# A change to a kernel

A Trainium2 kernel in raw Bass. Each change is traced through the code before it is run; then its result is given, and at the end why.

## The inputs

The reference program's inputs, by name, type and shape:

~~~text
L0_attn_a_hidden_states: float32 [4, 512, 128]
L0_attn_a_Wq: float32 [128, 128]
L0_attn_a_Wk: float32 [128, 128]
L0_attn_a_Wv: float32 [128, 128]
L0_attn_a_Wo: float32 [128, 128]
L0_attn_a_norm_w: float32 [16]
L0_attn_b_W_Q: float32 [128, 128]
L0_attn_b_W_K: float32 [128, 128]
L0_attn_b_W_V: float32 [128, 128]
L0_ffn_Wqkv: float32 [6, 128, 3072]
L0_ffn_q_scale: float32 [6, 64]
L0_ffn_k_scale: float32 [6, 64]
L0_ffn_Wo: float32 [6, 1024, 128]
L0_ffn_ln_g: float32 [6, 128]
L0_ffn_ln_b: float32 [6, 128]
L0_ffn_W1: float32 [6, 128, 682]
L0_ffn_b1: float32 [6, 682]
L0_ffn_W2: float32 [6, 341, 128]
L0_ffn_b2: float32 [6, 128]
~~~

## The kernel

This version passes the check below. Parts that the changes do not touch are left out, as marked.

~~~python
LOG = {}
import numpy as np
def build_hybrid(nc, x_in, tabs, wa, wb, wf, out):
    import math
    from contextlib import ExitStack
    import concourse.bass as bass
    from concourse import mybir
    F32, BF16 = mybir.dt.float32, mybir.dt.bfloat16
    ALU, ACT, AX = mybir.AluOpType, mybir.ActivationFunctionType, mybir.AxisListType
    C = 128
    B, N = 4, 512
    TOK = B * N
    DEPTH, HEADS, DH, WIN = 6, 16, 64, 32
    HQ = 4
    QUADS = HEADS // HQ
    TILES = N // 128
    FF = 341
    FFC = [128, 128, FF - 256]
    EPS = 1e-5
    AH, AD = 8, 16
    LN2 = math.log(2.0)
    ctx = ExitStack()
    with ctx:
        def sb(name, shape, dt=F32, scope=ctx):
            return scope.enter_context(nc.sbuf_tensor(name, shape, dt))
        def sem(name, scope=ctx):
            return scope.enter_context(nc.semaphore(name))
        class Signal:
            def __init__(self, name, per=1, count=1, ahead=0):
                self.sem, self.per, self.count, self.ahead = sem(name), per, count, ahead
        class Steps:
            def __init__(self, eng, step, used=((1, 0),)):
                self.eng, self.step = eng, step
                self.known = {} if isinstance(step, int) else {(m, c): eng.snap(step * m + c) for m, c in used}
            def count(self, sig, at=0):
                key = (sig.count * sig.per, (at + 1 + sig.ahead - sig.count) * sig.per)
                if isinstance(self.step, int):
                    assert self.step * key[0] + key[1] > 0
                    return self.step * key[0] + key[1]
                if key not in self.known:
                    LOG.setdefault(str(self.eng.engine), set()).add(key)
                    self.known[key] = self.eng.snap(self.step * key[0] + key[1])
                return self.known[key]
        ps = ctx.enter_context(nc.psum_tensor("ps", [128, 8, 512], F32))
        xT = sb("xT", [C, TOK])
        zT = sb("zT", [C, TOK])
# ... lines 47 to 50 left out
        def stage_a():
            scope = ExitStack()
            with scope:
                def t(name, shape):
                    return sb("a_" + name, shape, scope=scope)
# ... lines 56 to 62 left out
                S = {n: Signal("a_" + n) for n in (
# ... lines 64 to 69 left out
                def _(sp):
                    parts = [(xT[:, :], x_in), (mean_w[:, :], tabs["mean_w"]), (ident[:, :], tabs["ident"]),
                             (wq[:, :], wa["wq"]), (wk[:, :], wa["wk"]), (wv[:, :], wa["wv"]), (wo[:, :], wa["wo"]),
                             (headmask[:, :], tabs["headmask"]), (blockmask[:, :], tabs["blockmask"]),
                             (causal[:, :], tabs["causal"]), (nw[:, :], wa["nw"])]
                    sp.sem_inc(S["z"].sem, 1)
                    for dst, src in parts:
                        sp.dma_start(dst, src).then_inc(loaded, 16)
                    n_loaded[0] += 16 * len(parts)
                @block.tensor
                def _(pe):
                    pe.wait_ge(loaded, 16 * 11)
                    with pe.Fori(0, B) as b:
                        with pe.Fori(0, TILES) as i:
# ... lines 84 to 88 left out
                            nc.tensor.matmul(ps[:, 1, 0:128], mean_w[:, :], sq[:, :], start=True, stop=True).then_inc(S["var"].sem, 1)
                            pe.wait_ge(S["xn"].sem, now.count(S["xn"]))
                            nc.tensor.matmul(ps[:, 2, 0:128], wq[:, :], xn[:, :], start=True, stop=True)
                            nc.tensor.matmul(ps[:, 2, 128:256], wk[:, :], xn[:, :], start=True, stop=True)
                            nc.tensor.matmul(ps[:, 2, 256:384], xn[:, :], wv[:, :], start=True, stop=True)
                            nc.tensor.matmul(ps[:, 2, 384:512], xn[:, :], wk[:, :], start=True, stop=True).then_inc(S["prj"].sem, 1)
                            pe.wait_ge(S["prj_sb"].sem, now.count(S["prj_sb"]))
                            pe.wait_ge(S["kz"].sem, now.count(S["kz"]))
# ... lines 97 to 113 left out
                            pe.wait_ge(S["x"].sem, now.count(S["x"]))
                            nc.tensor.matmul(ps[:, 0, 0:128], mean_w[:, :], xT[:, cols], start=True, stop=True).then_inc(S["mean2"].sem, 1)
                            pe.wait_ge(S["sq2"].sem, now.count(S["sq2"]))
                            nc.tensor.matmul(ps[:, 1, 0:128], mean_w[:, :], sq[:, :], start=True, stop=True).then_inc(S["var2"].sem, 1)
                @block.scalar
                def _(act):
                    act.preload_act_table_set("natural_log_exp_and_others")
                    with act.Fori(0, B * TILES) as n:
# ... lines 122 to 124 left out
                        act.wait_ge(S["var"].sem, now.count(S["var"]))
                        nc.scalar.activation(rstd[:, :], ps[:, 1, 0:128], ACT.Ln, bias=EPS).then_inc(S["lnv"].sem, 1)
                        act.wait_ge(S["lnv"].sem, now.count(S["lnv"]))
                        nc.scalar.activation(rstd[:, :], rstd[:, :], ACT.Exp, scale=-0.5).then_inc(S["rstd"].sem, 1)
                        act.wait_ge(S["prj"].sem, now.count(S["prj"]))
                        nc.scalar.activation(prj[:, :], ps[:, 2, :], ACT.Copy).then_inc(S["prj_sb"].sem, 1)
# ... lines 131 to 142 left out
                        act.wait_ge(S["var2"].sem, now.count(S["var2"]))
                        nc.scalar.activation(rstd[:, :], ps[:, 1, 0:128], ACT.Ln, bias=EPS).then_inc(S["lnv2"].sem, 1)
                        act.wait_ge(S["lnv2"].sem, now.count(S["lnv2"]))
                        nc.scalar.activation(rstd[:, :], rstd[:, :], ACT.Exp, scale=-0.5).then_inc(S["rstd2"].sem, 1)
                @block.vector
                def _(dve):
                    dve.wait_ge(loaded, 16 * 11)
                    reset = sem("a_reset", scope)
                    with dve.Fori(0, B) as b:
# ... lines 152 to 154 left out
                        with dve.Fori(0, TILES) as i:
# ... lines 156 to 160 left out
                            dve.wait_ge(S["mean"].sem, now.count(S["mean"]))
                            nc.vector.tensor_tensor(xc[:, :], xT[:, cols], ps[:, 0, 0:128], ALU.subtract).then_inc(S["xc"].sem, 1)
                            dve.wait_ge(S["rstd"].sem, now.count(S["rstd"]))
                            nc.vector.tensor_tensor(xn[:, :], xc[:, :], rstd[:, :], ALU.mult).then_inc(S["xn"].sem, 1)
                            dve.wait_ge(S["prj_sb"].sem, now.count(S["prj_sb"]))
                            nc.vector.tensor_tensor_scan(zc[:, :], prj[:, 128:256], prj[:, 128:256], carry[:, :], ALU.add, ALU.bypass).then_inc(S["zc"].sem, 1)
                            nc.vector.tensor_tensor(kz[:, :, :], prj[:, 128:256].unsqueeze(1).broadcast_to([C, AH, 128]),
                                                    headmask[:, :].unsqueeze(2).broadcast_to([C, AH, 128]), ALU.mult).then_inc(S["kz"].sem, 1)
                            dve.wait_ge(S["zc"].sem, now.count(S["zc"]))
                            nc.vector.tensor_copy(carry[:, :], zc[:, 127:128]).then_inc(S["carry"].sem, 1)
                            nc.vector.tensor_tensor(qz[:, :], prj[:, 0:128], zc[:, :], ALU.mult).then_inc(S["qz"].sem, 1)
                            dve.wait_ge(S["s"].sem, now.count(S["s"]))
                            nc.vector.tensor_tensor(st[:, :, :], ps[:, 3:5, :].rearrange("p a (h q) -> p (a h) q", q=128),
                                                    causal[:, :].unsqueeze(1).broadcast_to([128, AH, 128]), ALU.mult).then_inc(S["st"].sem, 1)
                            dve.wait_ge(S["den1"].sem, now.count(S["den1"]))
                            nc.vector.tensor_scalar_max(den[:, :], den[:, :], 1.0).then_inc(S["denmax"].sem, 1)
                            nc.vector.tensor_tensor(upd[:, :], ps[:, 6, 0:128], blockmask[:, :], ALU.mult).then_inc(S["upd"].sem, 1)
                            dve.wait_ge(S["upd"].sem, now.count(S["upd"]))
                            dve.wait_ge(S["o"].sem, now.count(S["o"]))
                            nc.vector.tensor_tensor(state[:, :], state[:, :], upd[:, :], ALU.add).then_inc(S["state"].sem, 1)
                            dve.wait_ge(S["denmax"].sem, now.count(S["denmax"]))
                            nc.vector.reciprocal(den[:, :], den[:, :]).then_inc(S["rden"].sem, 1)
                            dve.wait_ge(S["rden"].sem, now.count(S["rden"]))
                            nc.vector.tensor_tensor(o[:, :].rearrange("p (h d) -> p h d", d=AD), ps[:, 5, 0:128].rearrange("p (h d) -> p h d", d=AD),
                                                    den[:, :].unsqueeze(2).broadcast_to([128, AH, AD]), ALU.mult).then_inc(S["on"].sem, 1)
                            dve.wait_ge(S["osq"].sem, now.count(S["osq"]))
                            nc.vector.tensor_reduce(ss[:, :], osq[:, :].rearrange("p (h d) -> p h d", d=AD), AX.X, ALU.add).then_inc(S["ss"].sem, 1)
                            dve.wait_ge(S["rr"].sem, now.count(S["rr"]))
                            nc.vector.tensor_tensor(o[:, :].rearrange("p (h d) -> p h d", d=AD), o[:, :].rearrange("p (h d) -> p h d", d=AD),
                                                    ss[:, :].unsqueeze(2).broadcast_to([128, AH, AD]), ALU.mult).then_inc(S["on2"].sem, 1)
                            dve.wait_ge(S["on2"].sem, now.count(S["on2"]))
                            nc.vector.tensor_tensor(o[:, :].rearrange("p (h d) -> p h d", d=AD), o[:, :].rearrange("p (h d) -> p h d", d=AD),
                                                    nw[:, :].unsqueeze(1).broadcast_to([128, AH, AD]), ALU.mult).then_inc(S["on3"].sem, 1)
                            dve.wait_ge(S["y"].sem, now.count(S["y"]))
                            nc.vector.tensor_tensor(xT[:, cols], xT[:, cols], ps[:, 7, 128:256], ALU.add).then_inc(S["x"].sem, 1)
                            dve.wait_ge(S["mean2"].sem, now.count(S["mean2"]))
                            nc.vector.tensor_tensor(xc[:, :], xT[:, cols], ps[:, 0, 0:128], ALU.subtract).then_inc(S["xc2"].sem, 1)
                            dve.wait_ge(S["rstd2"].sem, now.count(S["rstd2"]))
                            dve.wait_ge(S["state"].sem, now.count(S["state"]))
                            dve.wait_ge(S["carry"].sem, now.count(S["carry"]))
                            nc.vector.tensor_tensor(zT[:, cols], xc[:, :], rstd[:, :], ALU.mult).then_inc(S["z"].sem, 1)
        PAD = WIN
        NORM_FLOOR_INV = 1e12
        PRE = 24
        STEPS = DEPTH * B
        NJ = 3
        NO, SS, FB = (3, 4), (5, 6), 7
        def per_quad(name, per=1, ahead=0):
            return Signal(name, per, QUADS, ahead)
        ORDER = ([("qk", 0, i) for i in range(4)] + [("qk", 1, i) for i in range(4)] + [("v", 0, i) for i in range(TILES)]
# ... lines 211 to 229 left out
        wo_ready, fs_done = Signal("wo_ready"), Signal("fs_done", 2)
        F = {n: Signal("f_" + n) for n in ("x1", "mean", "xc", "sq", "var", "lnv", "rstd", "xn", "xa", "w2")}
        x2 = Signal("x2", 1, 1, 4)
        gate_ready, val_ready = Signal("gate_ready", 1, 3), Signal("val_ready", 1, 3)
        gate_done, val_done = Signal("gate_done", 1, 3), Signal("val_done", 1, 3, ahead=3)
        w_qkv = [Signal(f"w_qkv{g}", 32) for g in range(QUADS)]
        w_out, w_ff = Signal("w_out", 16), Signal("w_ff", 64)
        GRANTED = [xs_done, *qk_read, n_ready, rope_q, rope_k, s_ready, s_sub, p_tr, t_dma, *o_ready, *o_read, x2, val_done]
        SP_USES = [(1, -1), (1, 1), (1, 3), (2, -1), (2, 0), *((4, c) for c in range(-3, 2))]
        PE_USES = [(1, -1), (1, 2), *((2, c) for c in range(-2, 1)), (3, -5), (3, -4), (3, -3), (3, 0), *((4, c) for c in range(-4, 2)),
                   (32, 0), (64, -64), (64, -32), *((256, 64 * c) for c in range(-4, 1))]
        ACT_USES = [(1, -1), (2, -1), (2, 0), (3, -5), (3, -4), (3, -3), *((4, c) for c in range(-3, 2))]
        POOL_USES = [*((4, c) for c in range(-4, 1)), *((16, c) for c in range(-12, 1, 4))]
        DVE_USES = [(1, -1), (3, -5), (3, -4), (3, -3), *((4, c) for c in range(-4, 2)), *((8, c) for c in range(-6, 1, 2)),
                    *((256, 64 * c) for c in range(-4, 0))]
        def stage_ffn(phase):
            scope = ExitStack()
            with scope:
                def t(name, shape, dt=F32):
                    return sb(f"f{phase}_" + name, shape, dt, scope=scope)
# ... lines 250 to 266 left out
                N_CONST, N_ZERO = 7 * 16, 5
                block = scope.enter_context(nc.Block())
                L0, FIRST = phase * DEPTH, phase * STEPS
                def bank(*which):
                    return ps[:, ORDER.index(which) % NJ, :]
                def window(tile, i):
                    return 128 * tile + WIN * i
                def steps_of(eng, step):
                    step(FIRST, False, True)
                    with eng.Fori(FIRST + 1, FIRST + STEPS) as s:
                        step(s, True, True)
                    step(FIRST + STEPS, True, False)
                @block.sync
                def _(sp):
# ... lines 281 to 283 left out
                    def load_qkv(at):
                        for g in range(QUADS):
                            sp.dma_start(wqkv[:, g], wf["wqkv"][bass.ds(at, 1), :, g].rearrange("l c q n -> (l c) q n")).then_inc(w_qkv[g].sem, 16)
                            sp.dma_start(pa[:, g], wf["pa"][bass.ds(at, 1)].rearrange("l c n -> (l c) n")).then_inc(w_qkv[g].sem, 16)
                    def load_out(at):
                        sp.dma_start(wout[:, :, :], wf["wout"][bass.ds(at, 1)].rearrange("l (k p) n -> p (l k) n", p=128)).then_inc(w_out.sem, 16)
                    def load_ff(at):
                        sp.dma_start(w1[:, :], wf["w1"][bass.ds(at, 1)].rearrange("l c n -> (l c) n")).then_inc(w_ff.sem, 16)
                        sp.dma_start(w2[:, 0:2, :], wf["w2"][bass.ds(at, 1), 0:256].rearrange("l (k p) n -> p (l k) n", p=128)).then_inc(w_ff.sem, 16)
                        sp.dma_start(w2[0:FFC[2], 2, :], wf["w2"][bass.ds(at, 1), 256:FF].rearrange("l p n -> (l p) n")).then_inc(w_ff.sem, 16)
                        sp.dma_start(pf[:, :], wf["pf"][bass.ds(at, 1)].rearrange("l c n -> (l c) n")).then_inc(w_ff.sem, 16)
                    sp.wait_ge(zeroed, N_ZERO)
                    sp.dma_start(xs[0:64, :], zT[0:64, 0:N]).then_inc(xs_first, 16)
                    sp.dma_start(xs[64:128, 1:N], zT[64:128, 0:N - 1]).then_inc(xs_first, 16)
                    load_qkv(0)
                    for dst, src in ((ones[:, :], tabs["headsum"]), (tan2[:, :, :], tabs["tan2"]), (cos2[:, :, :], tabs["cos2"]),
# ... lines 300 to 304 left out
                    def step(s, prev, cur, new_layer=None):
# ... lines 306 to 310 left out
                        for k in range(QUADS):
# ... lines 312 to 318 left out
                            if k == 3 and cur:
                                sp.wait_ge(x2.sem, now.count(x2, -3))
                                sp.wait_ge(qk_ready[3].sem, now.count(qk_ready[3], 3))
                                sp.dma_start(xs[0:64, :], zT[0:64, bass.ds(next_col, N)]).then_inc(xs_done.sem, 16)
                                sp.dma_start(xs[64:128, 1:N], zT[64:128, bass.ds(next_col, N - 1)]).then_inc(xs_done.sem, 16)
                            if k == 3 and new_layer is not None:
                                sp.wait_ge(wo_ready.sem, now.count(wo_ready, -1))
                                load_out(new_layer)
                            if cur:
# ... lines 328 to 342 left out
                    def later_sequences(first):
                        with sp.Fori(1, B) as b:
                            step(first + b, True, True)
# ... lines 346 to 352 left out
                def _(pe):
                    def step(s, prev, cur):
# ... lines 355 to 357 left out
                        def bank_free(*which):
# ... lines 359 to 369 left out
                            elif kind == "gate":
                                pe.wait_ge(gate_done.sem, now.count(gate_done, i + 3 * (at - 1)))
                            else:
                                pe.wait_ge(val_done.sem, now.count(val_done, i + 3 * (at - 1)))
                        def project(g):
                            pe.wait_ge(w_qkv[g].sem, layer.count(w_qkv[g]))
                            for i in range(4):
                                bank_free("qk", g, i)
                                nc.tensor.matmul(bank("qk", g, i), wqkv[:, g, i, :], xs[:, :], start=True, stop=True).then_inc(qk_ready[i].sem, 1)
                        def project_v(i):
                            pe.wait_ge(w_qkv[2 * i + 1].sem, layer.count(w_qkv[2 * i + 1]))
                            for tile in range(TILES):
                                bank_free("v", i, tile)
                                nc.tensor.matmul(bank("v", i, tile), xs[:, 128 * tile:128 * tile + 128], wqkv[:, 2 * i:2 * i + 2, 4:6, :],
                                                 start=True, stop=True).then_inc(v_ready[tile].sem, 1)
                        def norms(g):
                            pe.wait_ge(sq_sum.sem, now.count(sq_sum, g))
                            for i in range(2):
                                pe.wait_ge(o_read[i].sem, now.count(o_read[i], g - 3))
                            for i in range(2):
                                last = nc.tensor.matmul(ps[:, NO[i], :], ones[:, :], sq[:, 2 * i, :], start=True, stop=True)
                            last.then_inc(n_ready.sem, 1)
                        def scores(g):
                            pe.wait_ge(s_sub.sem, now.count(s_sub, g - 1))
                            for j in range(2):
                                last = nc.tensor.matmul(ps[:, SS[j], :], identb[:, :], mask[:, j, :], start=True, stop=False, skip_group_check=True)
                            pe.wait_ge(rope_q.sem, now.count(rope_q, g))
                            pe.wait_ge(k_dma.sem, now.count(k_dma, g))
                            for tile in range(TILES):
                                for i in range(4):
                                    w0 = window(tile, i)
                                    rows = slice(32 * i, 32 * i + 32)
                                    for a in range(2):
                                        last = nc.tensor.matmul(ps[rows, SS[tile // 2], 256 * (tile % 2):256 * (tile % 2) + 256],
                                                                ab[:, g % 2, a, w0:w0 + WIN], kb[:, a, :, w0:w0 + 2 * WIN],
                                                                start=False, stop=a == 1, skip_group_check=True, tile_position=(0, 32 * i))
                            last.then_inc(s_ready.sem, 1)
                        def values(g):
                            at = g + 2 if cur else -1
                            pe.wait_ge(n_log.sem, now.count(n_log, at))
                            if not cur and g == -1:
                                for i in range(2):
                                    pe.wait_ge(o_read[i].sem, now.count(o_read[i], g - 1))
                            pe.wait_ge(vs_dma.sem, now.count(vs_dma, g // 2))
                            pe.wait_ge(t_dma.sem, now.count(t_dma, g))
                            for pair in range(2):
                                for tile in range(TILES):
                                    for h in (2 * pair, 2 * pair + 1):
                                        rows = slice(64 * (h % 2), 64 * (h % 2) + 64)
                                        for blk, val in ((0, vs), (1, v)):
                                            c0 = ((tile * HQ + h) * 2 + blk) * WIN
                                            d0 = 256 * (g % QUADS) + 64 * h
                                            last = nc.tensor.matmul(ps[rows, NO[pair], 128 * tile:128 * tile + 128],
                                                                    val[:, tile, d0:d0 + 64], tb[:, :, c0:c0 + WIN],
                                                                    start=blk == 0, stop=blk == 1, tile_position=(0, 64 * (h % 2)))
                                last.then_inc(o_ready[pair].sem, 1)
                        f = ps[:, FB, :]
                        def project_out(g):
                            if g == 0:
                                pe.wait_ge(x2.sem, now.count(x2, -2))
                                pe.wait_ge(w_out.sem, before.count(w_out))
                            for i in range(2):
                                pe.wait_ge(o_read[i].sem, now.count(o_read[i], g - QUADS))
                                last = nc.tensor.matmul(f, wout[:, 2 * g + i, :], ot[:, 2 * g + i, :], start=g + i == 0, stop=g + i == QUADS)
                            if g == QUADS - 1:
                                last.then_inc(wo_ready.sem, 1)
                        def hidden(kind, first, ready):
                            for j in range(3):
                                m = FFC[j]
                                bank_free(kind, -1, j)
                                nc.tensor.matmul(bank(kind, -1, j)[0:m], w1[:, first + 128 * j:first + 128 * j + m], fn[:, :],
                                                 start=True, stop=True).then_inc(ready.sem, 1)
                        if cur:
                            if not prev:
                                pe.wait_ge(xs_first, 32)
                            pe.wait_ge(xs_done.sem, now.count(xs_done, -1))
                            project(0)
                        if prev:
                            scores(-1)
                        if cur:
                            norms(0)
                        if prev:
                            project_out(0)
                            project_out(1)
                            values(-2)
                        if cur:
                            project(1)
                            scores(0)
                            norms(1)
                            project_v(0)
                        if prev:
                            project_out(2)
                            values(-1)
                        if cur:
                            project(2)
                        if prev:
                            project_out(3)
                        if cur:
                            scores(1)
                        if prev:
                            pe.wait_ge(fs_done.sem, now.count(fs_done, -1))
                            nc.tensor.matmul(f, mean_w[:, :], fs[:, :], start=True, stop=True).then_inc(F["mean"].sem, 1)
                        if cur:
                            norms(2)
                            project_v(1)
                        if prev:
                            pe.wait_ge(F["sq"].sem, now.count(F["sq"], -1))
                            nc.tensor.matmul(f, mean_w[:, :], fq[:, :], start=True, stop=True).then_inc(F["var"].sem, 1)
                        if cur:
                            values(0)
                        if prev:
                            pe.wait_ge(w_ff.sem, before.count(w_ff))
                            pe.wait_ge(F["xa"].sem, now.count(F["xa"], -1))
                            hidden("gate", FF, gate_ready)
                        if cur:
                            project(3)
                            scores(2)
                            norms(3)
                        if prev:
                            hidden("val", 0, val_ready)
                        if cur:
                            values(1)
                        if prev:
                            pe.wait_ge(val_done.sem, now.count(val_done, 2 - 3))
                            for j in range(3):
                                m = FFC[j]
# ... lines 496 to 504 left out
                def _(act):
                    def step(s, prev, cur):
                        now = Steps(act, s + 1, ACT_USES)
                        def evacuate(g):
                            act.wait_ge(n_ready.sem, now.count(n_ready, g - 1))
                            act.wait_ge(s_ready.sem, now.count(s_ready, g - 2))
                            for i in range(4):
                                act.wait_ge(qk_ready[i].sem, now.count(qk_ready[i], g))
                                nc.scalar.activation(sq[:, i, :], bank("qk", g, i), ACT.Square).then_inc(sq_done.sem, 1)
                                nc.scalar.activation(ab[:, g % 2, i, :], bank("qk", g, i), ACT.Identity, scale=pa[:, g, i:i + 1]).then_inc(qk_read[i].sem, 1)
                        def evacuate_v(i):
                            act.wait_ge(o_ready[1].sem, now.count(o_ready[1], 2 * i + 1 - QUADS))
                            for tile in range(TILES):
                                act.wait_ge(v_ready[tile].sem, now.count(v_ready[tile], i))
                                nc.scalar.activation(v[:, tile, 512 * i:512 * i + 512], bank("v", i, tile), ACT.Copy).then_inc(v_read[tile].sem, 1)
                        def inverse_norms(g):
                            act.wait_ge(rope_q.sem, now.count(rope_q, g - 1))
                            act.wait_ge(rope_k.sem, now.count(rope_k, g - 1))
                            act.wait_ge(n_ready.sem, now.count(n_ready, g))
                            nc.scalar.activation(rn[:, :, :], ps[:, 3:5, :], ACT.Ln, scale=2.0 ** PRE).then_inc(n_log.sem, 1)
                            act.wait_ge(n_log.sem, now.count(n_log, g))
                            nc.scalar.activation(rn[:, :, :], rn[:, :, :], ACT.Exp, scale=-0.5).then_inc(n_inv.sem, 1)
                        def exponentials(g):
                            act.wait_ge(s_sub.sem, now.count(s_sub, g))
                            nc.scalar.activation(p[:, g % 2, :], p[:, g % 2, :], ACT.Exp).then_inc(p_exp.sem, 1)
                        def evacuate_out(g):
                            for pair in range(2):
                                act.wait_ge(o_ready[pair].sem, now.count(o_ready[pair], g))
                                nc.scalar.activation(ot[:, 2 * (g % QUADS) + pair, :], ps[:, NO[pair], :], ACT.Copy).then_inc(o_read[pair].sem, 1)
                        if cur:
                            evacuate(0)
                            inverse_norms(0)
                        if prev:
                            exponentials(-1)
                            evacuate_out(-2)
                        if cur:
                            evacuate(1)
                            inverse_norms(1)
                            exponentials(0)
                            evacuate_v(0)
                        if prev:
                            evacuate_out(-1)
                        if cur:
                            evacuate(2)
                        if prev:
                            act.wait_ge(F["x1"].sem, now.count(F["x1"], -1))
                            nc.scalar.activation(fs[0:64, :], x1[0:64, :], ACT.Copy).then_inc(fs_done.sem, 1)
                            nc.scalar.activation(fs[64:128, 1:N], x1[64:128, 0:N - 1], ACT.Copy).then_inc(fs_done.sem, 1)
                            act.wait_ge(F["xc"].sem, now.count(F["xc"], -1))
                            nc.scalar.activation(fq[:, :], fc[:, :], ACT.Square).then_inc(F["sq"].sem, 1)
                        if cur:
                            inverse_norms(2)
                            exponentials(1)
                            evacuate_v(1)
                        if prev:
                            act.wait_ge(F["var"].sem, now.count(F["var"], -1))
                            nc.scalar.activation(fq[:, :], ps[:, FB, :], ACT.Ln, bias=EPS).then_inc(F["lnv"].sem, 1)
                            act.wait_ge(F["lnv"].sem, now.count(F["lnv"], -1))
                            nc.scalar.activation(fq[:, :], fq[:, :], ACT.Exp, scale=-0.5).then_inc(F["rstd"].sem, 1)
                            act.wait_ge(F["xn"].sem, now.count(F["xn"], -1))
                            nc.scalar.activation(fn[:, :], fc[:, :], ACT.Identity, bias=pf[:, 1:2], scale=pf[:, 0:1]).then_inc(F["xa"].sem, 1)
                        if cur:
                            evacuate_out(0)
                        if prev:
                            for j in range(3):
                                m = FFC[j]
                                act.wait_ge(gate_ready.sem, now.count(gate_ready, j - 3))
                                nc.scalar.activation(hid[0:m, j, :], bank("gate", -1, j)[0:m], ACT.Gelu, bias=pf[0:m, 3 + j:4 + j]).then_inc(gate_done.sem, 1)
                            act.preload_act_table_set("natural_log_exp_and_others")
                        if cur:
                            evacuate(3)
                            inverse_norms(3)
                            exponentials(2)
                            evacuate_out(1)
                    act.preload_act_table_set("natural_log_exp_and_others")
                    act.wait_ge(masked, 3)
                    act.wait_ge(zeroed, N_ZERO)
                    steps_of(act, step)
                @block.gpsimd
                def _(pool):
                    def step(s, prev, cur):
                        now = Steps(pool, s + 1, POOL_USES)
                        for k in range(QUADS):
                            if cur:
                                pool.wait_ge(sq_done.sem, now.count(sq_done, 4 * k + 3))
                                nc.gpsimd.tensor_tensor(sq[:, 0:3:2, :], sq[:, 0:3:2, :], sq[:, 1:4:2, :], ALU.add).then_inc(sq_sum.sem, 1)
                                pool.wait_ge(r_done.sem, now.count(r_done, k))
                                pool.wait_ge(gain.sem, now.count(gain, k))
                                nc.gpsimd.tensor_tensor(ab[:, k % 2, 0:2, :], u[:, 0:2, :], rn[:, 0:1, :].broadcast_to([128, 2, N]), ALU.mult).then_inc(rope_q.sem, 1)
                            if cur if k else prev:
                                g = k - 1
                                pool.wait_ge(p_inv.sem, now.count(p_inv, g))
                                prow = p[:, g % 2, :].rearrange("p (n k) -> p n k", k=64)
                                nc.gpsimd.tensor_tensor(prow, prow, rs[:, :].unsqueeze(2).broadcast_to([128, 16, 64]), ALU.mult).then_inc(p_norm.sem, 1)
                    nc.gpsimd.memset(kb[:, :, :, :], 0.0).then_inc(zeroed, 1)
                    nc.gpsimd.memset(vs[0:WIN, 0, :], 0.0).then_inc(zeroed, 1)
                    steps_of(pool, step)
                @block.vector
                def _(dve):
                    def step(s, prev, cur):
                        now = Steps(dve, s + 1, DVE_USES)
                        cols = slice(N * ((s - 1) % B), N * ((s - 1) % B) + N) if not (prev and cur) else bass.ds(((s - 1) & (B - 1)) * N, N)
                        f = ps[:, FB, :]
                        for k in range(QUADS):
                            if cur:
                                for i in range(4):
                                    dve.wait_ge(qk_read[i].sem, now.count(qk_read[i], k))
                                dve.wait_ge(rope_q.sem, now.count(rope_q, k - 1))
                                dve.wait_ge(rope_k.sem, now.count(rope_k, k - 1))
                                for a in range(2):
                                    nc.vector.tensor_tensor(u[:, a:4:2, :], ab[:, k % 2, 1 - a:4:2, :], tan2[:, a:a + 1, :].broadcast_to([128, 2, N]),
                                                            ALU.mult).then_inc(u_done.sem, 1)
                                dve.wait_ge(u_done.sem, now.count(u_done, k))
                                nc.vector.tensor_tensor(u[:, :, :], u[:, :, :], ab[:, k % 2, :, :], ALU.add).then_inc(r_done.sem, 1)
                            if k == 2 and prev:
                                dve.wait_ge(wo_ready.sem, now.count(wo_ready, -1))
                                nc.vector.tensor_tensor(x1[:, :], zT[:, cols], f, ALU.add).then_inc(F["x1"].sem, 1)
                            softmax = cur if k else prev
                            g = k - 1
                            prow = p[:, g % 2, :].rearrange("p (n k) -> p n k", k=64)
                            if softmax:
                                srow = ps[:, 5:7, :].rearrange("p a (n k) -> p (a n) k", k=64)
                                dve.wait_ge(s_ready.sem, now.count(s_ready, g))
                                nc.vector.tensor_reduce(mx[:, :], srow, AX.X, ALU.max).then_inc(s_max.sem, 1)
                                dve.wait_ge(s_max.sem, now.count(s_max, g))
                                dve.wait_ge(p_tr.sem, now.count(p_tr, g - 2))
                                nc.vector.tensor_tensor(prow, srow, mx[:, :].unsqueeze(2).broadcast_to([128, 16, 64]), ALU.subtract).then_inc(s_sub.sem, 1)
                            if k == 2 and prev:
                                dve.wait_ge(F["mean"].sem, now.count(F["mean"], -1))
                                nc.vector.tensor_tensor(fc[:, :], fs[:, :], f, ALU.subtract).then_inc(F["xc"].sem, 1)
                            if cur:
                                dve.wait_ge(n_inv.sem, now.count(n_inv, k))
                                nc.vector.scalar_tensor_tensor(out=rn[:, :, :], in0=rn[:, :, :], scalar=NORM_FLOOR_INV / 2 ** (PRE // 2), in1=cos2[:, :, :],
                                                               op0=ALU.min, op1=ALU.mult).then_inc(gain.sem, 1)
                                dve.wait_ge(gain.sem, now.count(gain, k))
                                dve.wait_ge(r_done.sem, now.count(r_done, k))
                                nc.vector.tensor_tensor(ab[:, k % 2, 2:4, :], u[:, 2:4, :], rn[:, 1:2, :].broadcast_to([128, 2, N]), ALU.mult).then_inc(rope_k.sem, 1)
                            if softmax:
                                dve.wait_ge(p_exp.sem, now.count(p_exp, g))
                                nc.vector.tensor_reduce(rs[:, :], prow, AX.X, ALU.add).then_inc(p_sum.sem, 1)
                                dve.wait_ge(p_sum.sem, now.count(p_sum, g))
                                nc.vector.reciprocal(rs[:, :], rs[:, :]).then_inc(p_inv.sem, 1)
                            if k == 2 and prev:
                                dve.wait_ge(F["rstd"].sem, now.count(F["rstd"], -1))
                                nc.vector.tensor_tensor(fc[:, :], fc[:, :], fq[:, :], ALU.mult).then_inc(F["xn"].sem, 1)
                            if softmax:
                                dve.wait_ge(p_norm.sem, now.count(p_norm, g))
                                dve.wait_ge(t_dma.sem, now.count(t_dma, g - 2))
                                nc.vector.transpose(pt[:, g % 2, :], p[:, g % 2, :]).then_inc(p_tr.sem, 1)
                        if prev:
                            for j in range(3):
                                m = FFC[j]
                                dve.wait_ge(gate_done.sem, now.count(gate_done, j - 3))
                                dve.wait_ge(val_ready.sem, now.count(val_ready, j - 3))
                                nc.vector.scalar_tensor_tensor(out=hid[0:m, j, :], in0=bank("val", -1, j)[0:m], scalar=pf[0:m, 6 + j:7 + j],
                                                               in1=hid[0:m, j, :], op0=ALU.add, op1=ALU.mult).then_inc(val_done.sem, 1)
                            dve.wait_ge(F["w2"].sem, now.count(F["w2"], -1))
                            nc.vector.scalar_tensor_tensor(out=zT[:, cols], in0=f, scalar=pf[:, 2:3], in1=x1[:, :], op0=ALU.add, op1=ALU.add).then_inc(x2.sem, 1)
                    nc.vector.memset(xs[64:128, 0:1], 0.0).then_inc(zeroed, 1)
                    nc.vector.memset(fs[64:128, 0:1], 0.0).then_inc(zeroed, 1)
                    nc.vector.memset(tb[:, :, :], 0.0).then_inc(zeroed, 1)
                    dve.wait_ge(consts, N_CONST)
                    nc.vector.tensor_copy(mask[:, 0, :], fq[:, :]).then_inc(masked, 1)
                    nc.vector.tensor_copy(mask[:, 1, :], fn[:, :]).then_inc(masked, 1)
                    nc.vector.tensor_copy(identb[:, :], fc[:, 0:128]).then_inc(masked, 1)
                    dve.wait_ge(masked, 3)
                    dve.wait_ge(zeroed, N_ZERO)
                    steps_of(dve, step)
        def stage_b():
            scope = ExitStack()
            with scope:
                def t(name, shape):
                    return sb("b_" + name, shape, scope=scope)
                wq, wk, wv = (t(n, [C, C]) for n in ("wq", "wk", "wv"))
                wqr, wkr = t("wqr", [C, C]), t("wkr", [C, C])
                qcos, qsin, kcos, ksin, decay = (t(n, [128, N]) for n in ("qcos", "qsin", "kcos", "ksin", "decay"))
                xb, xc, sq, xn = (t(n, [C, N]) for n in ("xb", "xc", "sq", "xn"))
# ... lines 682 to 685 left out
                S = {n: Signal("b_" + n) for n in names}
# ... lines 687 to 689 left out
                USES = [(1, 0), (1, 1), (2, 0), (4, 0)]
                block = scope.enter_context(nc.Block())
                @block.sync
                def _(sp):
                    sp.sem_inc(S["z"].sem, 1)
                    for dst, src in ((wq, wb["wq"]), (wk, wb["wk"]), (wv, wb["wv"]), (qcos, tabs["ret_qcos"]), (qsin, tabs["ret_qsin"]),
                                     (kcos, tabs["ret_kcos"]), (ksin, tabs["ret_ksin"]), (decay, tabs["ret_decay"])):
                        sp.dma_start(dst[:, :], src).then_inc(consts, 16)
                @block.tensor
                def _(pe):
                    pe.wait_ge(turned, 4)
                    with pe.Fori(0, B) as b:
# ... lines 702 to 705 left out
                        nc.tensor.matmul(ps[:, 1, :], mean_w[:, :], sq[:, :], start=True, stop=True).then_inc(S["var"].sem, 1)
                        pe.wait_ge(S["xn"].sem, now.count(S["xn"]))
                        for i, w in enumerate((wq, wqr, wk, wkr)):
                            nc.tensor.matmul(ps[:, 2 + i, :], w[:, :], xn[:, :], start=True, stop=True)
# ... lines 710 to 727 left out
                def _(act):
                    with act.Fori(0, B) as b:
# ... lines 730 to 734 left out
                        act.wait_ge(S["lnv"].sem, now.count(S["lnv"]))
                        nc.scalar.activation(sq[:, :], sq[:, :], ACT.Exp, scale=-0.5).then_inc(S["rstd"].sem, 1)
                        act.wait_ge(S["proj"].sem, now.count(S["proj"]))
                        nc.scalar.activation(v[:, :], ps[:, 6, :], ACT.Copy).then_inc(S["v_sb"].sem, 1)
# ... lines 739 to 745 left out
                def _(dve):
# ... lines 747 to 750 left out
                    with dve.Fori(0, B) as b:
                        now = Steps(dve, b + 1, USES)
                        cols = bass.ts(b, N)
                        dve.wait_ge(S["z"].sem, now.count(S["z"], -1))
                        nc.vector.tensor_tensor(xb[:, :], xT[:, cols], zT[:, cols], ALU.add).then_inc(S["x"].sem, 1)
                        dve.wait_ge(S["mean"].sem, now.count(S["mean"]))
                        nc.vector.tensor_tensor(xc[:, :], xb[:, :], ps[:, 0, :], ALU.subtract).then_inc(S["xc"].sem, 1)
                        dve.wait_ge(S["rstd"].sem, now.count(S["rstd"]))
                        nc.vector.tensor_tensor(xn[:, :], xc[:, :], sq[:, :], ALU.mult).then_inc(S["xn"].sem, 1)
                        dve.wait_ge(S["proj"].sem, now.count(S["proj"]))
                        for i, tab in enumerate((qcos, qsin, kcos, ksin)):
                            nc.vector.tensor_tensor(rope[:, i, :], ps[:, 2 + i, :], tab[:, :], ALU.mult).then_inc(S["rope4"].sem, 1)
                        dve.wait_ge(S["rope4"].sem, now.count(S["rope4"]))
                        for i in range(2):
                            nc.vector.tensor_tensor(qk[:, i, :], rope[:, 2 * i, :], rope[:, 2 * i + 1, :], ALU.add).then_inc(S["qk"].sem, 1)
                        dve.wait_ge(S["scores"].sem, now.count(S["scores"]))
                        for i in range(TILES):
                            nc.vector.tensor_tensor(st[:, i, 128 * i:N], ps[:, 2 + i, 128 * i:N], decay[:, 0:N - 128 * i], ALU.mult).then_inc(S["st"].sem, 1)
                        dve.wait_ge(S["ret"].sem, now.count(S["ret"]))
                        nc.vector.tensor_tensor(xb[:, :], xb[:, :], ps[:, 7, :], ALU.add).then_inc(S["x2"].sem, 1)
                        dve.wait_ge(S["mean2"].sem, now.count(S["mean2"]))
                        nc.vector.tensor_tensor(xc[:, :], xb[:, :], ps[:, 0, :], ALU.subtract).then_inc(S["xc2"].sem, 1)
                        nc.vector.tensor_copy(xT[:, cols], xb[:, :]).then_inc(S["xout"].sem, 1)
                        dve.wait_ge(S["rstd2"].sem, now.count(S["rstd2"]))
                        dve.wait_ge(S["xout"].sem, now.count(S["xout"]))
                        nc.vector.tensor_tensor(zT[:, cols], xc[:, :], sq[:, :], ALU.mult).then_inc(S["z"].sem, 1)
        def finish():
            summed, stored = sem("summed"), sem("stored")
            with nc.Block() as block:
                @block.vector
                def _(dve):
                    for b in range(B):
                        cols = slice(N * b, N * b + N)
                        nc.vector.tensor_tensor(xT[:, cols], xT[:, cols], zT[:, cols], ALU.add).then_inc(summed, 1)
                @block.sync
                def _(sp):
                    for b in range(B):
                        cols = slice(N * b, N * b + N)
                        sp.wait_ge(summed, b + 1)
                        sp.dma_start(out[:, cols], xT[:, cols]).then_inc(stored, 16)
                    sp.wait_ge(stored, 16 * B)
        stage_a()
# ... lines 793 to 796 left out
def constants():
    f = np.float32
    C = 128
# ... lines 800 to 814 left out
    four = lambda a: np.tile(a.T, (4, 1))
# ... lines 816 to 821 left out
    t["mask0"] = np.concatenate([np.tile(first, (1, 4)), np.tile(later, (1, 4))], 1)
    t["mask1"] = np.tile(later, (1, 8))
# ... lines 824 to 834 left out
def kernel(**inputs):
# ... lines 836 to 840 left out
    def give(name, a):
        a = np.ascontiguousarray(a)
        arrays[name] = a
        return nc.dram_tensor(name, a.shape, _mybir.dt.from_np(a.dtype), kind="ExternalInput").ap()
# ... lines 845 to 847 left out
    wa = {"wq": give("wq", i["L0_attn_a_Wq"].T), "wk": give("wk", i["L0_attn_a_Wk"].T), "wv": give("wv", i["L0_attn_a_Wv"].T),
          "wo": give("wo", i["L0_attn_a_Wo"].T), "nw": give("nw", np.tile(i["L0_attn_a_norm_w"][None, :], (128, 1)))}
# ... lines 850 to 854 left out
    qs, ks = (np.tile(i["L0_ffn_" + n].reshape(6, 1, 2, 32), (1, 4, 1, 1)).transpose(0, 1, 3, 2).reshape(6, 128, 2) for n in ("q_scale", "k_scale"))
# ... lines 856 to 862 left out
    out = nc.dram_tensor("y", (128, 2048), _mybir.dt.float32, kind="ExternalOutput").ap()
# ... lines 864 to 867 left out
~~~

## The check

Each version is built for the chip and then run in the instruction-level simulator with its race detector on. The run must end, and the outputs must be finite and agree with the reference within bounds. A version can fail by a data race, a semaphore race, a deadlock, NaN or inf, wrong values, a read of memory that it has not written, or a refusal by the build. The simulator fills memory that was never written with NaN and refuses most reads of bytes that still belong to an earlier tile.

## Change 1, to the kernel above

~~~diff
--- before.py
+++ after.py
@@ -455,8 +455,8 @@
                         if cur:
                             project(1)
                             scores(0)
+                            project_v(0)
                             norms(1)
-                            project_v(0)
                         if prev:
                             project_out(2)
                             values(-1)
@@ -470,8 +470,8 @@
                             pe.wait_ge(fs_done.sem, now.count(fs_done, -1))
                             nc.tensor.matmul(f, mean_w[:, :], fs[:, :], start=True, stop=True).then_inc(F["mean"].sem, 1)
                         if cur:
+                            project_v(1)
                             norms(2)
-                            project_v(1)
                         if prev:
                             pe.wait_ge(F["sq"].sem, now.count(F["sq"], -1))
                             nc.tensor.matmul(f, mean_w[:, :], fq[:, :], start=True, stop=True).then_inc(F["var"].sem, 1)
@@ -539,9 +539,9 @@
                             evacuate_out(-2)
                         if cur:
                             evacuate(1)
+                            evacuate_v(0)
                             inverse_norms(1)
                             exponentials(0)
-                            evacuate_v(0)
                         if prev:
                             evacuate_out(-1)
                         if cur:
@@ -553,9 +553,8 @@
                             act.wait_ge(F["xc"].sem, now.count(F["xc"], -1))
                             nc.scalar.activation(fq[:, :], fc[:, :], ACT.Square).then_inc(F["sq"].sem, 1)
                         if cur:
+                            evacuate_v(1)
                             inverse_norms(2)
-                            exponentials(1)
-                            evacuate_v(1)
                         if prev:
                             act.wait_ge(F["var"].sem, now.count(F["var"], -1))
                             nc.scalar.activation(fq[:, :], ps[:, FB, :], ACT.Ln, bias=EPS).then_inc(F["lnv"].sem, 1)
@@ -564,6 +563,7 @@
                             act.wait_ge(F["xn"].sem, now.count(F["xn"], -1))
                             nc.scalar.activation(fn[:, :], fc[:, :], ACT.Identity, bias=pf[:, 1:2], scale=pf[:, 0:1]).then_inc(F["xa"].sem, 1)
                         if cur:
+                            exponentials(1)
                             evacuate_out(0)
                         if prev:
                             for j in range(3):
@@ -606,6 +606,9 @@
                         cols = slice(N * ((s - 1) % B), N * ((s - 1) % B) + N) if not (prev and cur) else bass.ds(((s - 1) & (B - 1)) * N, N)
                         f = ps[:, FB, :]
                         for k in range(QUADS):
+                            if k == 2 and prev:
+                                dve.wait_ge(wo_ready.sem, now.count(wo_ready, -1))
+                                nc.vector.tensor_tensor(x1[:, :], zT[:, cols], f, ALU.add).then_inc(F["x1"].sem, 1)
                             if cur:
                                 for i in range(4):
                                     dve.wait_ge(qk_read[i].sem, now.count(qk_read[i], k))
@@ -616,9 +619,6 @@
                                                             ALU.mult).then_inc(u_done.sem, 1)
                                 dve.wait_ge(u_done.sem, now.count(u_done, k))
                                 nc.vector.tensor_tensor(u[:, :, :], u[:, :, :], ab[:, k % 2, :, :], ALU.add).then_inc(r_done.sem, 1)
-                            if k == 2 and prev:
-                                dve.wait_ge(wo_ready.sem, now.count(wo_ready, -1))
-                                nc.vector.tensor_tensor(x1[:, :], zT[:, cols], f, ALU.add).then_inc(F["x1"].sem, 1)
                             softmax = cur if k else prev
                             g = k - 1
                             prow = p[:, g % 2, :].rearrange("p (n k) -> p n k", k=64)
@@ -639,25 +639,26 @@
                                 dve.wait_ge(gain.sem, now.count(gain, k))
                                 dve.wait_ge(r_done.sem, now.count(r_done, k))
                                 nc.vector.tensor_tensor(ab[:, k % 2, 2:4, :], u[:, 2:4, :], rn[:, 1:2, :].broadcast_to([128, 2, N]), ALU.mult).then_inc(rope_k.sem, 1)
+                            if k == 2 and prev:
+                                dve.wait_ge(F["rstd"].sem, now.count(F["rstd"], -1))
+                                nc.vector.tensor_tensor(fc[:, :], fc[:, :], fq[:, :], ALU.mult).then_inc(F["xn"].sem, 1)
+                            if k == 3 and prev:
+                                for j in range(3):
+                                    m = FFC[j]
+                                    dve.wait_ge(gate_done.sem, now.count(gate_done, j - 3))
+                                    dve.wait_ge(val_ready.sem, now.count(val_ready, j - 3))
+                                    nc.vector.scalar_tensor_tensor(out=hid[0:m, j, :], in0=bank("val", -1, j)[0:m], scalar=pf[0:m, 6 + j:7 + j],
+                                                                   in1=hid[0:m, j, :], op0=ALU.add, op1=ALU.mult).then_inc(val_done.sem, 1)
                             if softmax:
                                 dve.wait_ge(p_exp.sem, now.count(p_exp, g))
                                 nc.vector.tensor_reduce(rs[:, :], prow, AX.X, ALU.add).then_inc(p_sum.sem, 1)
                                 dve.wait_ge(p_sum.sem, now.count(p_sum, g))
                                 nc.vector.reciprocal(rs[:, :], rs[:, :]).then_inc(p_inv.sem, 1)
-                            if k == 2 and prev:
-                                dve.wait_ge(F["rstd"].sem, now.count(F["rstd"], -1))
-                                nc.vector.tensor_tensor(fc[:, :], fc[:, :], fq[:, :], ALU.mult).then_inc(F["xn"].sem, 1)
                             if softmax:
                                 dve.wait_ge(p_norm.sem, now.count(p_norm, g))
                                 dve.wait_ge(t_dma.sem, now.count(t_dma, g - 2))
                                 nc.vector.transpose(pt[:, g % 2, :], p[:, g % 2, :]).then_inc(p_tr.sem, 1)
                         if prev:
-                            for j in range(3):
-                                m = FFC[j]
-                                dve.wait_ge(gate_done.sem, now.count(gate_done, j - 3))
-                                dve.wait_ge(val_ready.sem, now.count(val_ready, j - 3))
-                                nc.vector.scalar_tensor_tensor(out=hid[0:m, j, :], in0=bank("val", -1, j)[0:m], scalar=pf[0:m, 6 + j:7 + j],
-                                                               in1=hid[0:m, j, :], op0=ALU.add, op1=ALU.mult).then_inc(val_done.sem, 1)
                             dve.wait_ge(F["w2"].sem, now.count(F["w2"], -1))
                             nc.vector.scalar_tensor_tensor(out=zT[:, cols], in0=f, scalar=pf[:, 2:3], in1=x1[:, :], op0=ALU.add, op1=ALU.add).then_inc(x2.sem, 1)
                     nc.vector.memset(xs[64:128, 0:1], 0.0).then_inc(zeroed, 1)
~~~

### Trace

1. Hunks in order.
- PE, twice: `project_v(0)` moves ahead of `norms(1)` and `project_v(1)` ahead of `norms(2)`. Rotating banks 0-2, NO banks 3-4, `v_ready`, `n_ready`.
- ACT: `evacuate_v(0)` moves ahead of `inverse_norms(1)` and `exponentials(0)`. Buffer `v`, sem `v_read`.
- ACT: `evacuate_v(1)` moves ahead of `inverse_norms(2)`; `exponentials(1)` moves behind the `fn` activation. Buffers `v`, `p[:, 1]`, sem `p_exp`.
- DVE: the `x1` add moves to the top of k = 2. Bank 7, sem `F["x1"]`.
- DVE: the `fc` multiply moves before the wait for `p_exp`; the `hid` multiply moves from after the loop to k = 3, before that wait. Sems `F["xn"]`, `val_done`.

2. Does the bank rotation change? `bank` uses `ORDER.index(which) % NJ`. The calls on PE that take rotating banks keep the sequence qk0, qk1, v0, qk2, v1, gate, qk3, val; `norms` writes only banks 3 and 4. ACT also reads them in the same sequence. `bank_free` is partly left out, but each bank still meets the same occupants in the same order.

3. Can the first v group stall? PE reaches `project_v(0)` after `scores(0)`, which needs `s_sub(-1)`, `rope_q(0)` and `k_dma(0)`. On DVE k = 0, `rope_k(0)` needs `n_inv(0)`, which ACT issues before `evacuate(1)`. The v0 banks need `evacuate(1)`, whose waits are `n_ready(0)`, `s_ready(-1)` and `qk_ready(1)`. The fourth v tile reuses the first tile's bank, and ACT now drains it directly after `evacuate(1)`. With ACT and PE both doing v before norms(1), no cycle arises.

4. Is `v` overwritten too early? `evacuate_v(0)` waits `o_ready[1]` at 2*0+1-4 = -3, quad 1 of the previous step. `evacuate_v(1)` waits at -1, quad 3. The halves are columns 0:512 and 512:1024, and quads 2 and 3, still read by `values(-2)` and `values(-1)`, lie in the second half. PE waited `vs_dma` before those matmuls, so the DMA that read the old `v` is ordered too. The waits moved with their function.

5. NO banks: `norms(1)` waits `o_read` at -2 and `norms(2)` at -1. `evacuate_out(-2)` stays before both on ACT, and `evacuate_out(-1)` stays before `inverse_norms(2)`. `values(-1)` waits `n_log` at 1, which ACT reaches before `evacuate_out(-1)`. No reader or writer pair loses an edge.

6. Does the early `x1` wait close a cycle? DVE now needs `wo_ready` before the k = 2 rope. PE must pass `project_out(2)`, `values(-1)`, `project(2)` and `project_out(3)`. `values(-1)` needs `t_dma(-1)`, fed by `p_tr(-1)` at DVE k = 0, and `n_log(1)`. `project(2)` needs v0 drained and, for its fourth tile, ACT inside `evacuate(2)`. ACT gets there after `exponentials(0)`, fed by `s_sub(0)` at DVE k = 1, and `evacuate_out(-1)`. Nothing there needs DVE k = 2. The add reads bank 7 after `wo_ready`, and PE rewrites it only after `fs_done`, which follows `F["x1"]`.

7. Second v group: ACT waits `F["xc"]` before `evacuate_v(1)`. DVE gives it after `s_sub(1)` and `F["mean"]`; PE runs `scores(1)` and the mean matmul before `project_v(1)`. `scores(1)` needs `s_sub(0)`, `rope_q(1)` and `k_dma(1)`, all from k = 1. PE then does `norms(2)`, where `sq_sum(2)` needs Pool past `p_norm(0)`, and that needs `p_exp(0)`, already issued. It closes.

8. Does delaying `exponentials(1)` deadlock with DVE? ACT now reaches it only after `F["xn"]`. DVE gives `F["xn"]` after `rope_k(2)`, and `rope_k(2)` needs `n_inv(2)`, which ACT issues before the variance. PE supplies `F["var"]` before `values(0)`. DVE waits `p_exp(1)` only after the multiply, so the two moves match. The dropped `s_sub(1)` wait ahead of `fn` is still covered: ACT waited `F["xc"]`, later on the in-order DVE queue. The `fc` read by Square is ended by the `F["rstd"]` chain.

9. `p[:, 1]` at its later exponential: DVE wrote it with `s_sub(1)`, awaited in `exponentials`; the sum waits `p_exp(1)`. The next subtract into that slot, g = 3, waits `p_tr` at 1. Exp still runs before Gelu and the explicit table preload stays after Gelu, so no function changes its set.

10. The `hid` multiply at k = 3, middle trip: it waits `gate_done` and `val_ready` for j = 0..2. PE reaches `hidden("val")` after `project(3)`, `scores(2)` and `norms(3)`. `scores(2)` needs `s_sub(1)`, `rope_q(2)`, `k_dma(2)`. `norms(3)` needs `sq_sum(3)`, thus Pool past `p_norm(1)` with `p_inv(1)` from k = 2, and `o_read(0)` from `evacuate_out(0)`. The val banks need `evacuate(3)`. None needs `p_exp(2)` or `p_tr(2)`, whose DVE lines are now behind it. `values(1)`, which needs `t_dma(1)`, is after val on PE. ACT has finished Gelu before `evacuate(3)`.

11. Values in `hid` and `pf`: `gate_done` orders the Gelu write; `val_ready` follows PE's `w_ff` wait, so `pf` has landed for this read. The last DVE read of `pf` is still the `zT` update at the end. PE waits `val_done` before its `w2` matmuls, and the next Gelu write follows them through the next step's PE work.

12. Edge steps. In the first, `prev` is false: none of the FFN blocks is issued, and v and norms follow step 3. In the last, `cur` is false: `softmax` is false for k = 1..3, yet `k == 2 and prev` and `k == 3 and prev` still issue x1, xc, xn and val once each. PE issues `project_out(3)`, mean, var, gate, val in matching order, and `exponentials(1)` is absent like its consumer.

13. SP's `step` is partly left out. Its printed waits, `x2` at -3, `qk_ready[3]` at 3 and `wo_ready` at -1, are all met without DVE's later transposes. `v_read` and `val_done` are released no later relative to their consumers.

14. Semaphore counts: every moved call keeps its `count` argument, and each semaphore keeps one incrementing engine in one order, so no value is met by another increment. Registers and keys stay those of the same calls. DVE neighbours `x1`/`u`, `ab`/`fc` and `hid`/`rs` share no bytes, so no same-engine read-after-write appears between them; the Trainium skill warns that such a read needs a semaphore, and the moved multiply's read of `fc`, which DVE itself wrote, stands behind the `F["rstd"]` wait.

15. Weighing: no fault was found. The riskiest new dependency is `p_exp(1)` behind `F["xn"]`, closed by the DVE line `F["xn"]` now standing before `dve.wait_ge(p_exp.sem, now.count(p_exp, g))`. The riskiest access is the early `v` write, closed by the `o_ready[1]` wait. The remaining doubt sits in the unseen SP lines. The forecast is a pass.

Verdict before the run: it passes the check (chance of passing: 88 in 100).

### Result

The version passed the check.

## Why change 1 passed

A near version deadlocked:

~~~text
DeadlockException: Deadlock detected!
simulate(): machine quiescent with 14 timeline(s) still parked — deadlock:
  Core 0: DVE waits for ACT, ACT waits for DVE.
  The program has branches, so an instruction said to be still to come may never run.
  Core 0: DVE is stuck at I-2237 (TensorReduce, kernel.py:651): p_exp (Sem132) is 5 and must be >= 6. ACT I-1758 (Activation, kernel.py:529) adds 1 on each pass of its loop, and ACT is stuck in that lo
~~~

From that version to this one:

~~~diff
--- before.py
+++ after.py
@@ -640,4 +640,7 @@
                                 dve.wait_ge(r_done.sem, now.count(r_done, k))
                                 nc.vector.tensor_tensor(ab[:, k % 2, 2:4, :], u[:, 2:4, :], rn[:, 1:2, :].broadcast_to([128, 2, N]), ALU.mult).then_inc(rope_k.sem, 1)
+                            if k == 2 and prev:
+                                dve.wait_ge(F["rstd"].sem, now.count(F["rstd"], -1))
+                                nc.vector.tensor_tensor(fc[:, :], fc[:, :], fq[:, :], ALU.mult).then_inc(F["xn"].sem, 1)
                             if k == 3 and prev:
                                 for j in range(3):
@@ -652,7 +655,4 @@
                                 dve.wait_ge(p_sum.sem, now.count(p_sum, g))
                                 nc.vector.reciprocal(rs[:, :], rs[:, :]).then_inc(p_inv.sem, 1)
-                            if k == 2 and prev:
-                                dve.wait_ge(F["rstd"].sem, now.count(F["rstd"], -1))
-                                nc.vector.tensor_tensor(fc[:, :], fc[:, :], fq[:, :], ALU.mult).then_inc(F["xn"].sem, 1)
                             if softmax:
                                 dve.wait_ge(p_norm.sem, now.count(p_norm, g))
~~~

The easiest place to break was the ring that ACT's new order creates. ACT now reaches `exponentials(1)` only after `act.wait_ge(F["xn"].sem, now.count(F["xn"], -1))`. In this version DVE issues the multiply that ends in `.then_inc(F["xn"].sem, 1)` before `dve.wait_ge(p_exp.sem, now.count(p_exp, g))`. That multiply needs `F["rstd"]` and stands behind `rope_k(2)`. Both are fed by ACT and PE work ahead of `exponentials(1)`, so the ring stays open.

In the near version the same multiply stood after the two reductions of k = 2. DVE therefore waited for `p_exp` while ACT waited for `F["xn"]`. The message names DVE stuck at I-2237, a TensorReduce, with `p_exp` at 5 and 6 needed, and I-1758, an Activation, as the one that adds 1.

With `FIRST` = 0 and s = 1, the target is 4*2 + (g + 1 - 4) = g + 5, so 6 means g = 1, k = 2, in the first step with `prev` true. The ACT instruction that is parked is not printed in the part shown; it is likely the `F["xn"]` wait.

The deciding rule comes from the code and the message: each engine takes its own waits in program order, so two engines that each wait before the increment the other needs never move.

On a chip. No chip run of this version is shown, and a pass in the simulator leaves that open.

The trace in hindsight. The forecast was right. Step 8 decided it: "DVE waits `p_exp(1)` only after the multiply, so the two moves match"; the near version's deadlock confirms that this order is required.

Step 2 is false at "ACT also reads them in the same sequence": ACT reads qk, v and gate, while DVE reads the val banks through `bank("val", -1, j)`.

Step 14 is false at "each semaphore keeps one incrementing engine": `zeroed` is incremented by both Pool and DVE memsets. The change touches neither.

Step 2 leaned on the partly omitted `bank_free` and `ORDER`, and step 13 on SP lines that are left out. The pass settles both doubts for the simulator only.

To carry over. When a wait-and-produce block is moved later on one in-order engine past a wait on a second engine, check that the second engine issues the increment for that wait before it waits for the moved block's result, counting the first step in which both blocks run.
